# A change to a kernel

A Trainium2 kernel in raw Bass. Each change is traced through the code before it is run; then its result is given, and at the end why.

## The kernel

This version passes the check below. Parts that the changes do not touch are left out, as marked.

~~~python
from contextlib import ExitStack
import concourse.bass as bass
from concourse import mybir
ALU = mybir.AluOpType
ACT = mybir.ActivationFunctionType
AX = mybir.AxisListType
F32 = mybir.dt.float32
I32 = mybir.dt.int32
F16 = mybir.dt.float16
U32 = mybir.dt.uint32
P = 128
MASKED = -1e30
# ... lines 13 to 20 left out
    def __init__(self, sem, n, past=None):
        self.sem, self.n, self.past = sem, n, n if past is None else past
    def now(self, i, k=None):
        return i * self.n + (self.past + (self.n if k is None else k))
    def before(self, i, k=None):
# ... lines 26 to 30 left out
def bass_gnn_ffn_stack(nc, x, adj, adj_t, wq, wk, wv, wo, gate_w, routed_w, w1, att_src1, att_dst1, b1,
                       w2, att_src2, att_dst2, b2, expert_w, expert_b, mixer_w, mixer_b, out):
    B, N, D = x.shape
    NT = N // P
    KD = D // P
# ... lines 36 to 38 left out
    NE = gate_w.shape[2]
    H1, F1 = att_src1.shape
    KF = H1 * F1 // P
    EM = expert_w.shape[1]
    STEPS = B // 2
    TT = B * NT
    NTOK = B * N
    TOP = N // NE
    CH = P // NE
    SL = NE * TOP
    ST = SL // P
    QSCALE = float(DK) ** -0.5
    BIG = 2.0 * NTOK
    assert NT == 2 and KD == 2 and HC == 4 and SL == 2 * P and EM == 8 and H1 == 4 and KF == 4
# ... lines 53 to 57 left out
    BM_EQ = BM_IDX + ST
    BM_VAR = BM_EQ + 8 + 2 * ST + 1
    BM_Z, BM_Y, BM_NEW = BM_VAR + ST, BM_VAR + 2 * ST, BM_VAR + 3 * ST
    BM_VAR2 = BM_NEW + 3
    BM_Z2 = BM_VAR2 + 1
    M_CG, M_W2, M_ZT, M_ROUTED, M_SUMMED, M_ZT2 = (SINKHORN_ITERS + n for n in range(1, 7))
    SPLIT_STEPS, W1_STEPS = 8, 11
    XF = H1 * F1
# ... lines 66 to 76 stand in the diff
    with ExitStack() as ctx:
        stage = ctx
        def sb(name, shape, dt=F32):
            return stage.enter_context(nc.sbuf_tensor(name, shape, dt))
# ... lines 81 to 86 left out
        def sem(name):
            return ctx.enter_context(nc.semaphore(name))
# ... lines 89 to 97 left out
        w1_hi, w1_lo = (sb(s, [P, KD, H1 * F1], F16) for s in ("w1_hi", "w1_lo"))
        watt_hi, watt_lo = (sb(s, [P, KD, 2 * H1], F16) for s in ("watt_hi", "watt_lo"))
        w2_sb = sb("w2_sb", [P, KF, D + 2])
        att_b = sb("att_b", [P, 2, H1 * F1])
        att2_b = sb("att2_b", [P, 2, D])
        att_tmp = sb("att_tmp", [P, KD, H1 * F1])
        watt = sb("watt", [P, KD, 2 * H1])
        w1_sb = sb("w1_sb", [P, KD, H1 * F1])
        b1_sb = sb("b1_sb", [64, H1 * F1])
# ... lines 107 to 113 stand in the diff
        ew_lo = sb("ew_lo", [P, KD, EM * D], F16)
        eb_sb = sb("eb_sb", [P, D])
# ... lines 116 to 122 left out
        adj_in = pair("adj_in", [P, NT, N], I32)
# ... lines 124 to 137 left out
        coef = pair("coef", [P, NT, P])
        chunk_base_i = sb("chunk_base_i", [NE, CH * TOP], I32)
# ... lines 140 to 145 stand in the diff
            sb(s, [P, KD, D], F16) for s in ("wq_hi", "wq_lo", "wk_hi", "wk_lo", "wv_hi", "wv_lo"))
        z2T = pair("z2T", [P, 2, KD, N], F16)
# ... lines 148 to 168 left out
        top_at = sb("top_at", [P, TOP], U32)
# ... lines 170 to 176 left out
        tokg = sb("tokg", [P, 2, ST])
        tok_row = sb("tok_row", [P, SL])
        tok_u = sb("tok_u", [P, ST], U32)
        same = sb("same", [P, ST, SL])
        earlier = sb("earlier", [P, ST, SL])
# ... lines 182 to 188 stand in the diff
        yr = sb("yr", [P, ST, D])
        rw_sb = sb("rw_sb", [P, KD, NE, D])
        ew_sb = sb("ew_sb", [P, KD, EM * D])
        zrT_parts = sb("zrT_parts", [P, 2, KD, SL], F16)
# ... lines 193 to 195 left out
        wide = pair("wide", [P, N, H1])
        wide_masked = pair("wide_masked", [P, H1, N])
        relu = pair("relu", [P, H1, N])
# ... lines 199 to 205 left out
        hexp = pair("hexp", [P, H1 * F1])
# ... lines 207 to 242 left out
        ew_loaded = sem("ew_loaded")
        ew_scaled = sem("ew_scaled")
# ... lines 245 to 251 stand in the diff
         o_turned, oT_ready, y_made, x1_ready, gates_made, gates_kept) = (event(s, 2) for s in (
            "mask_ready", "z_ready", "z_turned", "zT_ready", "zT_lo_ready", "var_ready", "rstd_ready", "z2_ready",
# ... lines 254 to 260 left out
        s_step = sem("s_step")
# ... lines 262 to 269 left out
        routed_stored = sem("routed_stored")
        adj_loaded2, xk_loaded2 = ([e.go_on(STEPS) for e in both] for both in (adj_loaded, xk_loaded))
        xl_loaded2 = [e.go_on(STEPS) for e in x1_stored]
        wide_loaded = events2("wide_loaded", 16)
        var_ready2, rstd_ready2, mask_ready2 = (e.go_on(STEPS) for e in (var_ready, rstd_ready, mask_ready))
        adj_used2 = event("adj_used2", 2)
# ... lines 276 to 286 left out
            "logits_made", "shifted", "mexp_done", "coef_ready", "coef_turned", "coefT_ready"))
        experts_made, experts_used = event("experts_made", 18), event("experts_used", 18)
# ... lines 289 to 303 stand in the diff
            return ap.rearrange("(t p) d -> p t d", p=P)
        def apart(eng):
            eng.sem_inc(waits_over, 1)
        @block.sync
        def _(sp):
            def load(i, g):
                sp.dma_start(x_in[g][:, :, :], tiles(x[i * 2 + g])).then_inc(x_loaded[g].sem, 16)
                sp.dma_start(adj_in[g][:, :, :], tiles(adj[i * 2 + g])).then_inc(adj_loaded[g].sem, 16)
            def frame(i, g, has):
                if has(-1) and not has(0):
                    for s in range(ZD):
                        sp.wait_ge(zt_stored[s % 2].sem, zt_stored[s % 2].now(s // 2))
                        sp.dma_start(zt_in[s][:, :, :, :], zt_dram[s]).then_inc(zt_loaded[s], 16)
                if has(1) and has(3):
# ... lines 318 to 320 left out
                    apart(sp)
                    load(*near(i, g, 3))
                if has(-2):
                    rows = bass.ds((i - 1) * (2 * N) + g * N, N)
                    sp.wait_ge(x1_ready.sem, x1_ready.now(i - 1, g + 1))
                    sp.dma_start(tiles(x1_dram[rows, :]), x1[g][:, :, :]).then_inc(x1_stored[g].sem, 16)
                if has(0):
                    sp.dma_start(x_keep[g][:, :, :], tiles(x[i * 2 + g])).then_inc(xk_loaded[g].sem, 16)
                if has(-2):
                    sp.wait_ge(z2T_lo_ready.sem, z2T_lo_ready.now(i - 1, g + 1))
                    sp.dma_start(zt_dram[bass.ds((i - 1) * 2 + g, 1), :, :, :, :].rearrange("b p a c n -> p (b a) c n"),
# ... lines 332 to 334 left out
            for dst, src in ((wq_sb, wq), (wk_sb, wk), (wv_sb, wv), (wo_sb, wo)):
                sp.dma_start(dst[:, :, :], src.rearrange("(c p) n -> p c n", p=P)).then_inc(weights_in, 16)
            sp.dma_start(gw_sb[:, :, :], gate_w[0].rearrange("(c p) n -> p c n", p=P)).then_inc(weights_in, 16)
            sp.dma_start(w1_sb[:, :, :], w1.rearrange("(c p) n -> p c n", p=P)).then_inc(weights1_in, 16)
            for a, src in enumerate((att_src1, att_dst1)):
                sp.dma_start(att_b[:, a, :], src.rearrange("h f -> (h f)").partition_broadcast(P))\
                    .then_inc(weights1_in, 16)
            sp.wait_ge(zeros_ready, 7)
            for a in range(2):
                sp.dma_start(b1_sb[32 * a:32 * a + 1, :], b1.partition_broadcast(1)).then_inc(weights1_in, 16)
            frames(frame, sp)
            for g in range(2):
                sp.wait_ge(x1_stored[g].sem, x1_stored[g].after_all(STEPS))
            sp.wait_ge(gates_kept.sem, gates_kept.after_all(STEPS))
# ... lines 349 to 352 left out
            for dst, src in ((w2_sb[:, :, 0:D], w2.rearrange("(c p) n -> p c n", p=P)),
                             (mw_sb[:, :, :], mixer_w.rearrange("(c p) n -> p c n", p=P)),
                             (att2_b[:, 0, :], att_src2[0].partition_broadcast(P)),
                             (att2_b[:, 1, :], att_dst2[0].partition_broadcast(P)),
                             (b2_b[:, :], b2.partition_broadcast(P)),
                             (mb_b[:, :], mixer_b.partition_broadcast(P)),
                             ):
                sp.dma_start(dst, src).then_inc(weights2_in, 16)
            for a in range(4):
                sp.dma_start(eb_sb[32 * a:32 * a + EM, :], expert_b).then_inc(weights2_in, 16)
            sp.wait_ge(s_step, BM_TOP)
# ... lines 364 to 368 left out
            sp.wait_ge(s_step, BM_SLOT)
            sp.dma_start(slots_dram.rearrange("w e k -> e w k"), slot[:, :, :]).then_inc(s_dma2, 16)
            sp.wait_ge(s_dma2, 5 * 16)
            flat = slots_dram.rearrange("w e k -> w (e k)")
            for w in range(2):
# ... lines 374 to 387 stand in the diff
                j, h = near(i, g, 1)
                p, q = near(i, g, -1)
                if has(3):
                    if has(1):
                        sp.wait_ge(masked_ready.sem, masked_ready.now(j, 2 * h + 2))
                    load_wide(j + 1, h)
                if has(1):
                    if has(-1):
                        sp.wait_ge(x2_ready.sem, x2_ready.now(p, q + 1))
                    sp.dma_start(x_keep[h][:, :, :], tiles(x1_dram[bass.ds((j * 2 + h) * N, N), :]))\
# ... lines 398 to 401 left out
                if has(-2):
                    sp.wait_ge(experts_used.sem, experts_used.now(i - 1, 9 * g + 9))
                    sp.dma_start(tiles(out[(i - 1) * 2 + g]), acc[g][:, :, :]).then_inc(out_stored[g].sem, 16)
                if has(2) and has(4):
                    sp.wait_ge(adj_used2.sem, adj_used2.now(i + 1, g + 1))
                    load_adj(i + 2, g)
# ... lines 408 to 418 stand in the diff
        def _(pool):
            for e in events:
# ... lines 421 to 424 left out
            nc.gpsimd.affine_select(out=ident[:, :], in_=ident[:, :], compare_op=ALU.not_equal, fill=1.0, base=0,
                                    pattern=[[-1, P]], channel_multiplier=1).then_inc(s_pool, 1)
            pool.wait_ge(s_pool, 3)
            nc.gpsimd.iota(chunk_base_i[:, :], pattern=[[TT // CH * P, CH], [0, TOP]], base=0,
                           channel_multiplier=0).then_inc(s_pool, 1)
            nc.gpsimd.iota(spare_i[:, :], pattern=[[P, ST]], base=NTOK, channel_multiplier=1).then_inc(s_pool, 1)
# ... lines 431 to 435 left out
            def inverse_root(i, g, k, ready, done):
                pool.wait_ge(ready[g].sem, ready[g].now(i, k))
                nc.gpsimd.tensor_tensor(rstd[g][:, :], var[g][:, :], minus_half[:, :], ALU.pow)\
                    .then_inc(done[g].sem, 1)
            def inverse_root1(i, g, ready, done):
                pool.wait_ge(ready.sem, ready.now(i, g + 1))
                nc.gpsimd.tensor_tensor(rstd[g][:, :], var[g][:, :], minus_half[:, :], ALU.pow).then_inc(done.sem, 1)
            def frame(i, g, has):
                if has(1):
# ... lines 445 to 449 left out
                    apart(pool)
                    nc.gpsimd.tensor_scalar(mask_nm[h][:, :, :], adj_in[h][:, :, :], 0.0, MASKED,
                                            ALU.is_equal, ALU.mult).then_inc(mask_ready.sem, 1)
# ... lines 453 to 456 left out
            frames(frame, pool)
            pool.wait_ge(s_step, BM_COLMAX)
            nc.gpsimd.partition_all_reduce(colmax[:, :], col[:, :], P, bass.bass_isa.ReduceOp.max)\
                .then_inc(s_pool, 1)
            pool.wait_ge(ew_scaled, 8)
            pool.wait_ge(s_step, BM_CG + 1)
            nc.gpsimd.tensor_tensor(ew_lo[:, :, :], ew_sb[:, :, :], ew_hi[:, :, :], ALU.subtract)\
                .then_inc(weights2_ready, 1)
            pool.wait_ge(s_step, BM_IDX)
            for g in range(2):
                pool.wait_ge(x1_stored[g].sem, x1_stored[g].after_all(STEPS))
            for a in range(ST):
                nc.gpsimd.indirect_dma_start(out=xg[:, a, :], out_offset=None, in_=x1_dram[0:NTOK, :],
                                             in_offset=bass.IndirectOffsetOnAxis(ap=tok_u[:, a:a + 1], axis=0))\
                    .then_inc(s_dma, 16)
            pool.wait_ge(s_step, BM_EQ)
            for a in range(ST):
                nc.gpsimd.affine_select(out=earlier[:, a, :], in_=same[:, a, :], compare_op=ALU.is_gt, fill=0.0,
                                        base=a * P, pattern=[[-1, SL]], channel_multiplier=1)\
# ... lines 476 to 481 stand in the diff
                                             out_offset=bass.IndirectOffsetOnAxis(ap=dest_u[:, a:a + 1], axis=0))\
# ... lines 483 to 498 stand in the diff
                if has(-1):
                    inverse_root1(p, q, var_ready2, rstd_ready2)
                if has(0):
                    pool.wait_ge(wide2_kept.sem, wide2_kept.now(i, g + 1))
                    if has(-1):
                        pool.wait_ge(negmax2_ready.sem, negmax2_ready.now(p, q + 1))
# ... lines 505 to 522 stand in the diff
                            pool.wait_ge(wide_loaded[g].sem, wide_loaded[g].now(i + 1))
                            apart(pool)
                        if has(1):
                            pool.wait_ge(negmax_ready.sem, negmax_ready.now(j, 2 * h + k + 1))
# ... lines 527 to 532 stand in the diff
            def keep_probs(i, g, u):
                for h in range(2):
                    n = 8 * g + 2 * u + h + 1
# ... lines 536 to 561 stand in the diff
                def unit_exps(u):
                    act.wait_ge(max_ready.sem, max_ready.now(i, 4 * g + u + 1))
                    for k in range(4):
# ... lines 565 to 573 left out
                if has(-1):
                    keep_probs(p, q, 3)
                    if not has(0):
                        keep_xl(0)
                elif has(-2):
                    keep_xl(1)
# ... lines 580 to 604 left out
            frames(frame, act)
            def scale_experts(c, a):
                part = slice(a * (EM * D // 2), (a + 1) * (EM * D // 2))
# ... lines 608 to 614 stand in the diff
                keep_xl(n)
                if 7 <= n < 11:
                    if n == 7:
                        act.wait_ge(ew_loaded, 16)
# ... lines 619 to 625 stand in the diff
                p, q = near(i, g, -1)
                def keep_probsT(k):
# ... lines 628 to 630 left out
                def exps(k):
                    act.wait_ge(negmax_ready.sem, negmax_ready.now(j, 2 * h + k + 1))
                    for n in range(H1):
# ... lines 634 to 637 left out
                def norm(k):
                    act.wait_ge(rinv_ready.sem, rinv_ready.now(j, 2 * h + k + 1))
                    for n in range(H1):
# ... lines 641 to 649 left out
                def relus(k):
                    act.wait_ge(masked_ready.sem, masked_ready.now(j, 2 * h + k + 1))
                    act.wait_ge(xl_loaded2[h].sem, xl_loaded2[h].now(j))
                    for n in range(H1):
                        at = XF + H1 + n
                        ins = nc.scalar.activation(relu[k][:, n, :], wide_masked[k][:, n, :], ACT.Relu,
                                                   bias=xl[h][:, k, at:at + 1], scale=STEEP)
                    ins.then_inc(relu_done.sem, 1)
                if has(0):
# ... lines 659 to 668 stand in the diff
                        .then_inc(z3_hi_ready.sem, 1)
                if has(0):
# ... lines 671 to 710 left out
            frames(frame2, act)
        @block.tensor
        def _(pe):
            def transposes(dst, src, ident_=ident):
                for c in range(KD):
                    for t in range(NT):
                        ins = nc.tensor.transpose(dst[:, c, t * P:t * P + P], src[:, t, c * P:c * P + P],
# ... lines 718 to 725 left out
            def split_product(dst, lhs, rhs):
                n = 0
                for a, b in ((0, 0), (0, 1), (1, 0)):
                    for c in range(KD):
# ... lines 730 to 739 stand in the diff
                    for c in range(KD):
                        nc.tensor.matmul(big[b][:, t, :], zt[:, a, c, t * P:t * P + P], w[:, c, :],
                                         start=False, stop=(m == 5))
                        m += 1
                split_product(turn[b][:, t * 2 * H1:t * 2 * H1 + 2 * H1], lambda a, c: zt[:, a, c, t * P:t * P + P],
                              lambda b, c: (watt_hi, watt_lo)[b][:, c, :]).then_inc(half_made, 1)
            def halves(first, count):
                for k in range(first, first + count):
# ... lines 748 to 754 stand in the diff
                p, q = near(i, g, -1)
                def scores(u):
# ... lines 757 to 830 left out
                if has(-1):
                    values(p, q, 3)
                    if not has(0):
                        pe.wait_ge(setup_step, SPLIT_STEPS + W1_STEPS)
                        pe.wait_ge(max_ready.sem, max_ready.after_all(STEPS))
                        halves(0, 2)
                elif has(-2):
                    halves(2, 2)
# ... lines 839 to 866 left out
            frames(frame, pe)
            k = halves(4, 2)
            for n in range(SINKHORN_ITERS):
                pe.wait_ge(s_step, BM_G0 + 4 * n + 1)
                nc.tensor.matmul(work[1][:, 0:NE], ones[:, :], col[:, :], start=True, stop=True).then_inc(s_mm, 1)
                k = halves(k, 2)
            pe.wait_ge(s_step, BM_CG)
# ... lines 874 to 876 left out
            k = halves(k, 16)
            pe.wait_ge(setup_step, SPLIT_STEPS + W1_STEPS + 4)
            product(work[1][:, 0:D + 2], lambda c: ones[:, :], lambda c: w2_sb[:, c, :], KF).then_inc(s_mm, 1)
            k = halves(k, 2 * ZT_AT - k)
            pe.wait_ge(s_step, BM_Z)
# ... lines 882 to 889 left out
            pe.wait_ge(s_step, BM_Y)
            for a in range(ST):
# ... lines 892 to 903 stand in the diff
                j, h = near(i, g, 1)
                p, q = near(i, g, -1)
                def expert(cg, u):
                    t, two = u % 2, u // 2
                    n = 0
                    for w, zt in ((ew_hi, z3_hi), (ew_hi, z3_lo), (ew_lo, z3_hi)):
                        for c in range(KD):
                            ins = nc.tensor.matmul(bank[t], zt[cg][:, c, t * P:t * P + P],
# ... lines 912 to 927 left out
                def first_layer(a):
                    for n in range(2 * a, 2 * a + 2):
                        ins = product(work2(a)[:, n % 2, :].rearrange("p (k d) -> p k d", k=NT),
                                      lambda m: xl[g][:, m, n * F1:n * F1 + F1],
# ... lines 932 to 955 left out
                if has(0):
                    pe.wait_ge(turn_kept2.sem, turn_kept2.now(i, 4 * g + 4))
                    pe.wait_ge(xl_loaded2[g].sem, xl_loaded2[g].now(i))
# ... lines 959 to 968 left out
                if has(-1):
                    pe.wait_ge(z3_hi_ready.sem, z3_hi_ready.now(p, q + 1))
                    pe.wait_ge(z3_lo_ready.sem, z3_lo_ready.now(p, q + 1))
                    for t in range(NT):
                        n = 0
                        for w, zt in ((mw_hi, z3_hi), (mw_hi, z3_lo), (mw_lo, z3_hi)):
                            for c in range(KD):
                                ins = nc.tensor.matmul(spare_bank[0][:, t * EM:t * EM + EM],
                                                       zt[q][:, c, t * P:t * P + P],
# ... lines 978 to 1015 left out
            frames(frame2, pe)
        @block.vector
        def _(v):
# ... lines 1019 to 1035 left out
            def moments(link, g, src, ready):
                for t in range(NT):
                    ins = nc.vector.bn_stats(stats[g][:, t, :], src[:, t, :])
                link(ins)
                apart(v)
# ... lines 1041 to 1044 left out
            def normalise(g, dst, src, done):
                for t in range(NT):
                    ins = nc.vector.tensor_scalar(dst[:, t, :], src[:, t, :], mv[g][:, t, 0:1],
                                                  rstd[g][:, t:t + 1], ALU.subtract, ALU.mult)
                ins.then_inc(done, 1)
            def low_part(lo, src, hi, scale):
                return nc.vector.scalar_tensor_tensor(out=lo, in0=src, scalar=scale, in1=hi, op0=ALU.mult,
                                                      op1=ALU.subtract)
            def split_weights():
                v.wait_ge(weights_in, 5 * 16)
                for n, (full, hi, lo) in enumerate(((wq_sb, wq_hi, wq_lo), (wk_sb, wk_hi, wk_lo),
                                                    (wv_sb, wv_hi, wv_lo), (gw_sb, gw_hi, gw_lo))):
                    nc.vector.tensor_scalar(hi[:, :, :], full[:, :, :], SPLIT, None, ALU.mult).then_inc(setup_step, 1)
                    v.wait_ge(setup_step, 2 * n + 1)
                    low_part(lo[:, :, :], full[:, :, :], hi[:, :, :], SPLIT).then_inc(setup_step, 1)
            done = [0]
            def setup(ins):
                done[0] += 1
                ins.then_inc(setup_step, 1)
                v.wait_ge(setup_step, SPLIT_STEPS + done[0])
            def parts(full, hi, lo):
                setup(nc.vector.tensor_scalar(hi[:, :, :], full[:, :, :], SPLIT, None, ALU.mult))
                setup(nc.vector.scalar_tensor_tensor(out=lo[:, :, :], in0=full[:, :, :], scalar=SPLIT,
                                                     in1=hi[:, :, :], op0=ALU.mult, op1=ALU.subtract))
            def split_first_layer():
                v.wait_ge(setup_step, SPLIT_STEPS)
                v.wait_ge(weights1_in, 5 * 16)
                for a in range(2):
                    setup(nc.vector.tensor_tensor(att_tmp[:, :, :], w1_sb[:, :, :],
                                                  att_b[:, a, :].unsqueeze(1).broadcast_to([P, KD, H1 * F1]), ALU.mult))
                    setup(nc.vector.tensor_reduce(watt[:, :, a * H1:a * H1 + H1],
# ... lines 1076 to 1080 left out
                setup(nc.vector.tensor_scalar(b1_parts[:, :], b1_sb[:, :], SPLIT, None, ALU.mult))
                setup(nc.vector.scalar_tensor_tensor(out=b1_parts[32:64, :], in0=b1_sb[32:64, :], scalar=SPLIT,
                                                     in1=b1_parts[32:64, :], op0=ALU.mult, op1=ALU.subtract))
                assert done[0] == W1_STEPS
# ... lines 1085 to 1092 left out
            def frame(i, g, has):
# ... lines 1094 to 1097 left out
                def row_max1(u):
# ... lines 1099 to 1106 left out
                    apart(v)
                    for k in range(HC):
                        ins = nc.vector.tensor_tensor_reduce(masked[u % 2][:, k, :],
                                                             big4(0 if u == 0 else 1)[:, k, :],
                                                             mask_nm[g][:, k % 2, :], -1.0, -2 * MASKED,
# ... lines 1112 to 1122 left out
                if has(-2):
# ... lines 1124 to 1126 left out
                    nc.vector.scalar_tensor_tensor(out=x1[g][:, :, :], in0=work2(g), scalar=1 / (SPLIT * PROB_SPLIT),
                                                   in1=x_keep[g][:, :, :], op0=ALU.mult, op1=ALU.add)\
# ... lines 1129 to 1147 left out
                if has(-1):
# ... lines 1149 to 1152 left out
                    nc.vector.scalar_tensor_tensor(
# ... lines 1154 to 1156 left out
                        op0=ALU.max, op1=ALU.mult).then_inc(o_ready.sem, 1)
# ... lines 1158 to 1165 left out
                if has(-2):
                    v.wait_ge(gates_made.sem, gates_made.now(i - 1, g + 1))
                    nc.vector.tensor_scalar(gates[:, bass.ds((i - 1) * (2 * NT) + g * NT, NT), :],
                                            work[g][:, 0:NT * NE].rearrange("p (t e) -> p t e", e=NE),
                                            GATE_FLOOR * SPLIT ** 2, SPLIT ** -2, ALU.max, ALU.mult)\
# ... lines 1171 to 1178 left out
            frames(frame, v)
            step = [0]
            def chain(ins):
                step[0] += 1
                ins.then_inc(s_step, 1)
                v.wait_ge(s_step, step[0])
            def w2_att(a):
                tmp = att_tmp[:, :, :].rearrange("p c (h f) -> p (c h) f", f=D)
                setup(nc.vector.tensor_tensor(tmp, w2_sb[:, :, 0:D],
                                              att2_b[:, a, :].unsqueeze(1).broadcast_to([P, KF, D]), ALU.mult))
                setup(nc.vector.tensor_reduce(w2_sb[:, :, D + a], tmp, AX.X, ALU.add))
            def mixer_parts():
# ... lines 1191 to 1193 left out
                setup(nc.vector.tensor_scalar(steep_shift[:, :], steep_shift[:, :], -STEEP, None, ALU.mult))
                setup(nc.vector.tensor_scalar(eb_parts[:, :], eb_sb[:, :], SPLIT, None, ALU.mult))
                for at in (32, 96):
                    setup(nc.vector.scalar_tensor_tensor(out=eb_parts[at:at + 32, :], in0=eb_sb[at:at + 32, :],
                                                         scalar=SPLIT, in1=eb_parts[at:at + 32, :], op0=ALU.mult,
                                                         op1=ALU.subtract))
                parts(mw_sb, mw_hi, mw_lo)
            v.wait_ge(gates_kept.sem, gates_kept.after_all(STEPS))
            for g in range(2):
                v.wait_ge(x1_stored[g].sem, x1_stored[g].after_all(STEPS))
# ... lines 1204 to 1208 left out
            chain(nc.vector.tensor_tensor(gates[:, :, :], gates[:, :, :],
                                          col[:, :].unsqueeze(1).broadcast_to([P, TT, NE]), ALU.mult))
            assert step[0] == BM_G0
            for n in range(SINKHORN_ITERS):
# ... lines 1213 to 1215 left out
                ins = nc.vector.tensor_tensor(gates[:, :, :], gates[:, :, :],
                                              col[:, :].unsqueeze(1).broadcast_to([P, TT, NE]), ALU.mult)
# ... lines 1218 to 1223 left out
                if n < SINKHORN_ITERS - 1:
                    chain(nc.vector.tensor_tensor(gates[:, :, :], gates[:, :, :],
                                                  rowi[:, :].unsqueeze(2).broadcast_to([P, TT, NE]), ALU.mult))
            chain(nc.vector.tensor_tensor(whole[:, :, :], gates[:, :, :],
                                          row[:, :].unsqueeze(2).broadcast_to([P, TT, NE]), ALU.is_ge))
            chain(nc.vector.tensor_tensor(gates[:, :, :], gates[:, :, :],
                                          rowi[:, :].unsqueeze(2).broadcast_to([P, TT, NE]), ALU.mult))
# ... lines 1231 to 1251 left out
            chain(nc.vector.tensor_scalar(over[:, :], cand[:, :], 0.5, BIG, ALU.is_gt, ALU.mult))
# ... lines 1253 to 1255 left out
            chain(nc.vector.tensor_scalar(over[:, :], over[:, :], float(NTOK), None, ALU.add))
            chain(nc.vector.scalar_tensor_tensor(out=over[:, :], in0=cand2[:, :], scalar=-1.0, in1=over[:, :],
                                                 op0=ALU.is_equal, op1=ALU.mult))
# ... lines 1259 to 1262 left out
            chain(nc.vector.scalar_tensor_tensor(out=slot[:, 0, :], in0=slot[:, 1, :], scalar=BIG, in1=top2[:, :],
                                                 op0=ALU.mult, op1=ALU.subtract))
            chain(nc.vector.tensor_scalar(slot[:, 0, :], slot[:, 0, :], float(NTOK), None, ALU.add))
# ... lines 1266 to 1271 left out
            for a in range(ST):
# ... lines 1273 to 1280 left out
            chain(nc.vector.tensor_tensor(dest[:, :], dest[:, :], dup[:, :], ALU.mult))
            chain(nc.vector.tensor_tensor(dest[:, :], dest[:, :], tokg[:, 0, :], ALU.add))
            chain(nc.vector.tensor_copy(dest_u[:, :], dest[:, :]))
            v.wait_ge(s_dma, 32)
            for a in range(ST):
# ... lines 1286 to 1290 left out
            for a in range(ST):
                chain(nc.vector.tensor_scalar(zr[:, a, :], xg[:, a, :], mv[0][:, a, 0:1], rstd[0][:, a:a + 1],
                                              ALU.subtract, ALU.mult))
            assert step[0] == BM_Z
            v.wait_ge(s_mm, M_ROUTED)
            for a in range(ST):
                chain(nc.vector.tensor_scalar(yr[:, a, :], work[1][:, a * D:a * D + D], tokg[:, 1, a:a + 1], None,
                                              ALU.mult))
            assert step[0] == BM_Y
            v.wait_ge(s_mm, M_SUMMED)
            for a in range(ST):
                chain(nc.vector.scalar_tensor_tensor(out=xg[:, a, :], in0=work[0][:, a * D:a * D + D],
                                                     scalar=times[:, a:a + 1], in1=xg[:, a, :],
                                                     op0=ALU.mult, op1=ALU.add))
# ... lines 1305 to 1320 left out
            low_part(zrT_parts[:, 1, :, :], work2(0), zrT_parts[:, 0, :, :], SPLIT).then_inc(routed_low, 1)
            def frame2(i, g, has):
# ... lines 1323 to 1472 left out
~~~

## The check

Each version is built for the chip and then run in the instruction-level simulator with its race detector on. The run must end, and the outputs must be finite and agree with the reference within bounds. A version can fail by a data race, a semaphore race, a deadlock, NaN or inf, wrong values, a read of memory that it has not written, or a refusal by the build. The simulator fills memory that was never written with NaN and refuses most reads of bytes that still belong to an earlier tile.

## Change 1, to the kernel above

~~~diff
--- before.py
+++ after.py
@@ -66,11 +66,14 @@
     XW = XF + 2 * H1
     ZD, XD = 4, 4
     ZT_AT = 25
+    LATE = 27
     P_BASE, P_COLMAX, P_EARLIER, P_RSTD, P_RSTD2 = 7, 8, 8 + ST, 9 + ST, 10 + ST
     x1_dram = nc.dram_tensor("x1_dram", (NTOK + SL, D), F32, kind="Internal").ap()
     zt_dram = nc.dram_tensor("zt_dram", (B, P, 2, KD, N), F16, kind="Internal").ap()
     xl_dram = nc.dram_tensor("xl_dram", (NTOK + SL, H1 * F1 + 2 * H1), F32, kind="Internal").ap()
     asrc_dram = nc.dram_tensor("asrc_dram", (NTOK + SL, H1), F32, kind="Internal").ap()
+    xl_late = nc.dram_tensor("xl_late", (NTOK + SL, XW), F32, kind="Internal").ap()
+    asrc_late = nc.dram_tensor("asrc_late", (NTOK + SL, H1), F32, kind="Internal").ap()
     cand_v_dram = nc.dram_tensor("cand_v_dram", (P, TOP), F32, kind="Internal").ap()
     cand_i_dram = nc.dram_tensor("cand_i_dram", (P, TOP), F32, kind="Internal").ap()
     slots_dram = nc.dram_tensor("slots_dram", (2, NE, TOP), F32, kind="Internal").ap()
@@ -107,7 +110,7 @@
         b1_parts = sb("b1_parts", [64, H1 * F1], F16)
         ones_split = sb("ones_split", [64, P], F16)
         zt_in = [sb(f"zt_in_{s}", [P, 2, KD, N], F16) for s in range(ZD)]
-        xl = [sb(f"xl_{s}", [P, NT, XW]) for s in range(XD)]
+        xl = [sb(f"xl_{s}", [P, NT, XW]) for s in range(XD + 1)]
         mask_ds = pair("mask_ds", [P, NT, N])
         b2_b = sb("b2_b", [P, D])
         ew_hi = sb("ew_hi", [P, KD, EM * D], F16)
@@ -140,6 +143,7 @@
         chunk_base = sb("chunk_base", [NE, CH * TOP])
         spare_i = sb("spare_i", [P, ST], I32)
         spare = sb("spare", [P, ST])
+        dest_u = sb("dest_u", [P, ST], U32)
         stage = ExitStack()
         wq_sb, wk_sb, wv_sb = (sb(s, [P, KD, D]) for s in ("wq_sb", "wk_sb", "wv_sb"))
         wq_hi, wq_lo, wk_hi, wk_lo, wv_hi, wv_lo = (
@@ -182,7 +186,6 @@
         times = sb("times", [P, ST])
         dup = sb("dup", [P, ST])
         dest = sb("dest", [P, ST])
-        dest_u = sb("dest_u", [P, ST], U32)
         xg = sb("xg", [P, ST, D])
         zr = sb("zr", [P, ST, D])
         zrT = sb("zrT", [P, KD, SL])
@@ -245,7 +248,9 @@
         x_loaded, adj_loaded, xk_loaded = (events2(s, 16) for s in ("x_loaded", "adj_loaded", "xk_loaded"))
         x1_stored, zt_stored = events2("x1_stored", 16), events2("zt_stored", 16)
         zt_loaded = [sem(f"zt_loaded_{s}") for s in range(ZD)]
-        xl_stored = [sem(f"xl_stored_{s}") for s in range(XD)]
+        xl_stored = [sem(f"xl_stored_{s}") for s in range(XD + 1)]
+        asrc_scattered = sem("asrc_scattered")
+        late_scattered = sem("late_scattered")
         half_made, xl_kept = sem("half_made"), sem("xl_kept")
         (mask_ready, z_ready, z_turned, zT_ready, zT_lo_ready, var_ready, rstd_ready, z2_ready, z2_turned, z2T_ready,
          z2T_lo_ready, var2_ready, rstd2_ready, qk_made, q_kept, v_made, v_hi_kept, v_lo_kept, o_made, o_ready,
@@ -289,15 +294,19 @@
         LINKS_B = 19
         vec_link2 = vec_link.go_on(STEPS + 2, 2 * LINKS_B)
         out_stored = [e.go_on(STEPS) for e in zt_stored]
+        def at_slot(k):
+            return k % XD if k <= LATE else (2, XD)[(k - LATE - 1) % 2]
+        def used_slot(k):
+            return sum(n != LATE and at_slot(n) == at_slot(k) for n in range(k))
         def near(i, g, d):
             return i + (g + d) // 2, (g + d) % 2
-        def frames(frame, eng):
+        def frames(frame, eng, loops=STEPS - 3):
             for f in range(-2, 2):
                 frame(f // 2, f % 2, lambda d, f=f: 0 <= f + d < B)
-            with eng.Fori(0, STEPS - 3) as r:
+            with eng.Fori(0, loops) as r:
                 for g in range(2):
                     frame(r + 1, g, lambda d: True)
-            for f in range(B - 4, B + 2):
+            for f in range(2 * loops + 2, B + 2):
                 frame(f // 2, f % 2, lambda d, f=f: 0 <= f + d < B)
         block = ctx.enter_context(nc.Block())
         def tiles(ap):
@@ -374,14 +383,17 @@
                 sp.dma_start(tokg[:, w, :], flat[w].rearrange("(a p) -> p a", p=P),
                              allow_slow_non_contiguous=True).then_inc(s_dma2, 16)
             sp.dma_start(tok_row[:, :], flat[0].partition_broadcast(P)).then_inc(s_dma2, 16)
+            def is_late(i, g):
+                return isinstance(i, int) and 2 * i + g >= LATE
             def load_xl(i, g):
-                sp.dma_start(xl[g][:, :, :], tiles(xl_dram[bass.ds((i * 2 + g) * N, N), :]))\
-                    .then_inc(xl_loaded2[g].sem, 16)
-            def load_wide(i, g, even=0):
-                rows = bass.ds((i * 2 + g) * N, N)
+                rows = (xl_late if is_late(i, g) else xl_dram)[bass.ds((i * 2 + g) * N, N), :]
+                sp.dma_start(xl[g][:, :, :], tiles(rows)).then_inc(xl_loaded2[g].sem, 16)
+            def load_wide(i, g):
+                if is_late(i, g):
+                    sp.wait_ge(late_scattered, 4 * 16)
+                rows = (asrc_late if is_late(i, g) else asrc_dram)[bass.ds((i * 2 + g) * N, N), :]
                 sp.dma_start(wide[g][:, :, :].rearrange("p n h -> p (n h)"),
-                             asrc_dram[rows, :].rearrange("n h -> (n h)").partition_broadcast(P))\
-                    .then_inc(wide_loaded[g].sem, 16)
+                             rows.rearrange("n h -> (n h)").partition_broadcast(P)).then_inc(wide_loaded[g].sem, 16)
             def load_adj(i, g):
                 sp.dma_start(adj_in[g][:, :, :], tiles(adj_t[i * 2 + g])).then_inc(adj_loaded2[g].sem, 16)
             def frame2(i, g, has):
@@ -408,11 +420,12 @@
             sp.wait_ge(mask_ready.sem, mask_ready.after_all(STEPS))
             for g in range(2):
                 load_adj(0, g)
-            sp.wait_ge(routed_stored, 96)
+            sp.wait_ge(asrc_scattered, 32)
             load_wide(0, 0)
+            sp.wait_ge(routed_stored, 64)
             for g in range(2):
                 load_xl(0, g)
-            frames(frame2, sp)
+            frames(frame2, sp, (LATE - 5) // 2)
             for g in range(2):
                 sp.wait_ge(out_stored[g].sem, out_stored[g].after_all(STEPS))
         @block.gpsimd
@@ -476,6 +489,20 @@
                     .then_inc(s_pool, 1)
             pool.wait_ge(s_step, BM_VAR)
             nc.gpsimd.tensor_tensor(rstd[0][:, :], var[0][:, :], minus_half[:, :], ALU.pow).then_inc(s_pool, 1)
+            def edge_mask(i, g):
+                pool.wait_ge(adj_loaded2[g].sem, adj_loaded2[g].now(i))
+                apart(pool)
+                nc.gpsimd.tensor_scalar(mask_ds[g][:, :, :], adj_in[g][:, :, :], 0.0, MASKED,
+                                        ALU.is_le, ALU.mult).then_inc(adj_used2.sem, 1)
+                pool.wait_ge(adj_used2.sem, adj_used2.now(i, g + 1))
+                apart(pool)
+                nc.gpsimd.affine_select(out=mask_ds[g][:, :, :], in_=mask_ds[g][:, :, :],
+                                        compare_op=ALU.not_equal, fill=0.0, base=0,
+                                        pattern=[[P, NT], [-1, N]], channel_multiplier=1)\
+                    .then_inc(mask_ready2.sem, 1)
+            pool.wait_ge(s_step, BM_Z)
+            for g in range(2):
+                edge_mask(0, g)
             pool.wait_ge(s_step, BM_NEW)
             for a in range(ST):
                 nc.gpsimd.indirect_dma_start(out=x1_dram, in_=xg[:, a, :], in_offset=None,
@@ -483,16 +510,20 @@
                     .then_inc(routed_stored, 16)
             pool.wait_ge(s_step, BM_VAR2)
             nc.gpsimd.tensor_tensor(rstd[0][:, :], var[0][:, :], minus_half[:, :], ALU.pow).then_inc(s_pool, 1)
+            def scatter(rows_dram, src, done):
+                for a in range(ST):
+                    nc.gpsimd.indirect_dma_start(out=rows_dram, in_=src(a), in_offset=None,
+                                                 out_offset=bass.IndirectOffsetOnAxis(ap=dest_u[:, a:a + 1], axis=0))\
+                        .then_inc(done, 16)
+            def routed_rows(a):
+                return xl[at_slot(LATE)][:, a, :]
+            def routed_terms(a):
+                return xl[at_slot(LATE)][:, a, XF:XF + H1]
             for s in range(XD):
-                pool.wait_ge(xl_stored[s], 32 * (B // XD))
-            pool.wait_ge(xl_kept, B + 1)
-            for a in range(ST):
-                nc.gpsimd.indirect_dma_start(out=xl_dram, in_=xl[B % XD][:, a, :], in_offset=None,
-                                             out_offset=bass.IndirectOffsetOnAxis(ap=dest_u[:, a:a + 1], axis=0))\
-                    .then_inc(routed_stored, 16)
-                nc.gpsimd.indirect_dma_start(out=asrc_dram, in_=xl[B % XD][:, a, XF:XF + H1], in_offset=None,
-                                             out_offset=bass.IndirectOffsetOnAxis(ap=dest_u[:, a:a + 1], axis=0))\
-                    .then_inc(routed_stored, 16)
+                pool.wait_ge(xl_stored[s], 32 * sum(at_slot(k) == s for k in range(LATE)))
+            pool.wait_ge(xl_kept, LATE + 1)
+            scatter(asrc_dram, routed_terms, asrc_scattered)
+            scatter(xl_dram, routed_rows, routed_stored)
             def frame2(i, g, has):
                 j, h = near(i, g, 1)
                 p, q = near(i, g, -1)
@@ -505,18 +536,9 @@
                     nc.gpsimd.tensor_tensor(masked2[:, :, :], wide2[:, :].unsqueeze(1).broadcast_to([P, NT, N]),
                                             mask_ds[g][:, :, :], ALU.add).then_inc(masked2_ready.sem, 1)
                 if has(2):
-                    pool.wait_ge(adj_loaded2[g].sem, adj_loaded2[g].now(i + 1))
                     if has(0):
                         pool.wait_ge(masked2_ready.sem, masked2_ready.now(i, g + 1))
-                    apart(pool)
-                    nc.gpsimd.tensor_scalar(mask_ds[g][:, :, :], adj_in[g][:, :, :], 0.0, MASKED,
-                                            ALU.is_le, ALU.mult).then_inc(adj_used2.sem, 1)
-                    pool.wait_ge(adj_used2.sem, adj_used2.now(i + 1, g + 1))
-                    apart(pool)
-                    nc.gpsimd.affine_select(out=mask_ds[g][:, :, :], in_=mask_ds[g][:, :, :],
-                                            compare_op=ALU.not_equal, fill=0.0, base=0,
-                                            pattern=[[P, NT], [-1, N]], channel_multiplier=1)\
-                        .then_inc(mask_ready2.sem, 1)
+                        edge_mask(i + 1, g)
                     for k in range(NT):
                         if k == 0:
                             pool.wait_ge(mask_ready2.sem, mask_ready2.now(i + 1, g + 1))
@@ -527,6 +549,11 @@
                         nc.gpsimd.tensor_tensor(wide_masked[k][:, :, :], wide[g][:, :, :].rearrange("p n h -> p h n"),
                                                 mask_ds[g][:, k, :].unsqueeze(1).broadcast_to([P, H1, N]), ALU.add)\
                             .then_inc(masked_ready.sem, 1)
+                    if has(1) and not has(0):
+                        for s in {at_slot(k) for k in range(LATE + 1, B + 1)}:
+                            pool.wait_ge(xl_stored[s], 32 * sum(k != LATE and at_slot(k) == s for k in range(B + 1)))
+                        scatter(xl_late, routed_rows, late_scattered)
+                        scatter(asrc_late, routed_terms, late_scattered)
             frames(frame2, pool)
         @block.scalar
         def _(act):
@@ -536,26 +563,30 @@
                     act.wait_ge(turn_made.sem, turn_made.now(i, n))
                     nc.scalar.activation(probsT_hi[u % 2][:, 2 * h:2 * h + 2, :, :], turned(h),
                                          ACT.Copy, scale=PROB_SPLIT).then_inc(turn_kept_a.sem, 1)
-            def keep_xl(n):
-                s, b = n % XD, n % 2
-                if n >= XD:
-                    act.wait_ge(xl_stored[s], 32 * (n // XD))
+            def keep_xl(k):
+                s, b = at_slot(k), k % 2
+                n = k if k < LATE else k - 1
+                if used_slot(k):
+                    act.wait_ge(xl_stored[s], 32 * used_slot(k))
                 for t in range(NT):
-                    act.wait_ge(half_made, 2 * n + t + 1)
+                    act.wait_ge(half_made, 2 * k + t + 1)
                     nc.scalar.activation(xl[s][:, t, 0:XF], big[b][:, t, :], ACT.Copy, scale=SPLIT ** -2)
                 made = turn[b][:, 0:NT * 2 * H1].rearrange("p (t h) -> p t h", h=2 * H1)
                 nc.scalar.activation(xl[s][:, :, XF:XF + H1], made[:, :, 0:H1], ACT.Copy, scale=SPLIT ** -2)
                 nc.scalar.activation(xl[s][:, :, XF + H1:XW], made[:, :, H1:2 * H1], ACT.Copy,
                                      scale=STEEP / SPLIT ** 2).then_inc(xl_kept, 1)
+                if k == LATE:
+                    return
                 if n + ZD < B:
                     m = n + ZD
                     act.wait_ge(zt_stored[m % 2].sem, zt_stored[m % 2].now(m // 2))
                     nc.scalar.dma_start(zt_in[m % ZD][:, :, :, :], zt_dram[m]).then_inc(zt_loaded[m % ZD], 16)
-                if n < B:
-                    act.wait_ge(xl_kept, n + 1)
-                    nc.scalar.dma_start(tiles(xl_dram[n * N:n * N + N, :]), xl[s][:, :, :]).then_inc(xl_stored[s], 16)
-                    nc.scalar.dma_start(tiles(asrc_dram[n * N:n * N + N, :]), xl[s][:, :, XF:XF + H1])\
-                        .then_inc(xl_stored[s], 16)
+                rows = slice(n * N, n * N + N)
+                act.wait_ge(xl_kept, k + 1)
+                nc.scalar.dma_start(tiles((xl_late if n >= LATE else xl_dram)[rows, :]), xl[s][:, :, :])\
+                    .then_inc(xl_stored[s], 16)
+                nc.scalar.dma_start(tiles((asrc_late if n >= LATE else asrc_dram)[rows, :]), xl[s][:, :, XF:XF + H1])\
+                    .then_inc(xl_stored[s], 16)
             def frame(i, g, has):
                 j, h = near(i, g, 1)
                 p, q = near(i, g, -1)
@@ -608,7 +639,7 @@
                 nc.scalar.activation(ew_sb[:, c, part], ew_sb[:, c, part], ACT.Copy, scale=SPLIT).then_inc(ew_scaled, 1)
                 act.wait_ge(ew_scaled, 2 * (2 * c + a) + 1)
                 nc.scalar.copy(ew_hi[:, c, part], ew_sb[:, c, part]).then_inc(ew_scaled, 1)
-            for n in range(2, B):
+            for n in range(2, LATE):
                 if n == ZT_AT:
                     act.wait_ge(s_mm, M_ZT)
                     nc.scalar.copy(zrT[:, :, :], work2(0)).then_inc(s_all, 1)
@@ -619,7 +650,8 @@
                     scale_experts((n - 7) // 2, (n - 7) % 2)
             act.wait_ge(s_mm, M_ZT2)
             nc.scalar.activation(zrT_parts[:, 0, :, :], work2(0), ACT.Copy, scale=SPLIT).then_inc(s_all, 1)
-            keep_xl(B)
+            for k in range(LATE, B - 1):
+                keep_xl(k)
             act.wait_ge(weights2_ready, 2)
             def frame2(i, g, has):
                 j, h = near(i, g, 1)
@@ -659,10 +691,14 @@
                     keep_probsT(0)
                 if has(1):
                     relus(0)
+                    if not has(0):
+                        keep_xl(B - 1)
                 if has(0):
                     keep_probsT(1)
                 if has(1):
                     relus(1)
+                    if not has(0):
+                        keep_xl(B)
                 if has(-1):
                     act.wait_ge(z3_turned.sem, z3_turned.now(p, q + 1))
                     nc.scalar.activation(z3_hi[q][:, :, :], spare2(1), ACT.Copy, scale=SPLIT)\
@@ -730,10 +766,10 @@
                         ins = nc.tensor.matmul(dst, lhs(a, c), rhs(b, c), start=(n == 0), stop=(n == 3 * KD - 1))
                         n += 1
                 return ins
-            def half(n, t, zt):
-                b = n % 2
-                if t == 0 and n >= 2:
-                    pe.wait_ge(xl_kept, n - 1)
+            def half(k, t, zt):
+                b = k % 2
+                if t == 0 and k >= 2:
+                    pe.wait_ge(xl_kept, k - 1)
                 nc.tensor.matmul(big[b][:, t, :], ones_split[:, :], b1_parts[:, :], start=True, stop=False)
                 m = 0
                 for a, w in ((0, w1_hi), (0, w1_lo), (1, w1_hi)):
@@ -748,7 +784,7 @@
                     n, t = k // 2, k % 2
                     if t == 0:
                         pe.wait_ge(zt_loaded[n % ZD], 16 * (n // ZD + 1))
-                    half(n, t, zt_in[n % ZD])
+                    half(n if n < LATE else n + 1, t, zt_in[n % ZD])
                 return first + count
             def frame(i, g, has):
                 j, h = near(i, g, 1)
@@ -892,12 +928,14 @@
                 ins = product(work[0][:, a * D:a * D + D], lambda c: same[:, c, a * P:a * P + P],
                               lambda c: yr[:, c, :], ST)
             ins.then_inc(s_mm, 1)
-            k = halves(k, 2 * B - k)
+            k = halves(k, 2 * LATE - k)
             pe.wait_ge(s_step, BM_Z2)
             transposes(work2(0), zr).then_inc(s_mm, 1)
             pe.wait_ge(routed_low, 1)
             for t in range(NT):
-                half(B, t, zrT_parts)
+                half(LATE, t, zrT_parts)
+            halves(k, 2 * B - k)
+            pe.wait_ge(xl_kept, B + 1)
             pe.wait_ge(weights2_ready, 2)
             pe.wait_ge(weights2_in, 10 * 16)
             def frame2(i, g, has):
~~~

### Trace

1. Hunks in order.
 - Constants and DRAM: `LATE = 27`; new `xl_late`, `asrc_late`.
 - SBUF: `xl` grows to `XD + 1` = 5 tiles; `dest_u` moves to before `stage = ExitStack()`.
 - Semaphores: a fifth `xl_stored`, plus `asrc_scattered`, `late_scattered`.
 - Helpers: `at_slot`, `used_slot`; `frames` gets `loops`.
 - SP: `is_late`, `load_xl`, `load_wide` pick a DRAM table; `load_wide(0, 0)` waits on `asrc_scattered`; `routed_stored` 96 becomes 64; `frames(frame2, sp, (LATE - 5) // 2)`.
 - Pool: `edge_mask` for frames 0 and 1 moves ahead of the routed scatter; scatters are split, with a late pair in frame2.
 - ACT: `keep_xl` is renumbered, with its last two calls inside frame2.
 - PE: `half(LATE)` stands in the middle; new wait `xl_kept, B + 1`.

2. Numbers. B is not printed; B = 32 is used as a worked value (STEPS = 16), and the formulas are kept. `at_slot` gives k%4 up to 27, so 27 uses slot 3. Then 28, 29, 30, 31, 32 use 2, 4, 2, 4, 2. Slot 3 is not rewritten after 27, and slots 0 and 1 are not touched after 25.

3. Do PE and ACT agree on numbering? PE runs halves 0 to 26 as k, then `half(LATE, t, zrT_parts)`, then tokens 27 to 31 as halves 28 to 32. ACT runs `range(2, LATE)`, then 27 to 30, then 31 and 32 in frame2. `half_made` reaches 2k+2 after half k in both numberings. PSUM parity is `k % 2` on both sides: 27 uses big[1], 28 big[0]. `pe.wait_ge(xl_kept, k - 1)` before half 28 asks for 27, so k = 26 has left big[0]. Numbers agree.

4. zt_in. `n = k if k < LATE else k - 1`; k = 27 returns before the load, and k = 28 (n = 27) loads m = 31. Slot 3 receives tokens 3, 7, ..., 31, eight loads, and PE waits 16*(31//4+1) = 128. The load follows `half_made` for the same token's two halves, so the old contents are no longer needed.

5. xl_stored counts. Before LATE the stores per slot are 7, 7, 7, 6. `pool.wait_ge(xl_stored[s], 32 * sum(...))` asks for 224, 224, 224, 192. Can k = 28's stores meet the wait for 224 on slot 2 in place of k = 26's? `keep_xl(28)` first waits `32 * used_slot(28)` = 224, so they are not issued until the earlier ones have landed. Late waits: slot 2 needs 7+3 = 10 stores, 320; slot 4 needs 2, 64. k = 27 stores nothing and is excluded by `k != LATE`. Every wait demands both DMAs of a pair in full.

6. Deadlock between PE's `pe.wait_ge(xl_kept, B + 1)` and ACT's frame2? At f = -1 ACT does relus(0), keep_xl(31), relus(1), keep_xl(32). Those need `asrc_scattered` 32 and `routed_stored` 64, both issued after `xl_kept` 28. keep_xl(31) needs half 31, which waits `xl_kept` 30; half 32 waits 31, given by keep_xl(30) and earlier. No printed link requires PE's frame2 first.

7. Pool at f = -1 waits `negmax_ready.now(j, 2 * h + k + 1)` for frame 0, fed by relus through Vector, then for the late stores. ACT's relu(1) and keep_xl(32) do not need Pool's f = -1. Vector's frame2 lines are left out, so its exact order cannot be checked.

8. Late loads. SP's loop has 11 trips, frames 2 to 23; its largest wide load is 23+3 = 26. From f = 24 on the indices are Python ints, so `isinstance(i, int)` holds and frame 27 is the first late one. The tail runs `range(24, 34)`, so no frame is lost. `load_wide` waits `late_scattered` 64 = four scatters. `load_xl`'s call is left out; xl[g] is shared by frames two apart and used at has(1) and has(0), so its load should fall after that frame's wide load.

9. DRAM contents. Early rows: dense stores to xl_dram, then routed scatter. Late rows: dense stores to xl_late, then `scatter(xl_late, ...)` after all late dense stores. `dest_u` names all destinations, so each table also gets rows of the other range; those are not read there. Rows read from a late table are all written densely first.

10. `dest_u` and xl[3] at the late scatter. `dest_u` is now outside the staged memory, so third-stage tiles cannot cover it. Slot 3 is written only by keep_xl(27), covered by `pool.wait_ge(xl_kept, LATE + 1)`. Tile space grows by 2*520*4 = 4160 bytes for xl; the total cannot be formed from the printed allocations.

11. edge_mask early. It waits `adj_loaded2[g].now(0)`, loaded by SP after `mask_ready.after_all(STEPS)` and before any scatter wait, so no cycle. `mask_ready2` continues that semaphore, and its first increment needs the adj load that follows SP's wait, so SP's wait cannot be met by it. Frames 0 and 1 skip the frame2 call through `if has(0)`; each frame is masked once. The affine_select still follows `adj_used2`, and the first reader waits `mask_ready2`.

12. Removed ordering. Earlier, `load_wide(0, 0)` followed all 96 of `routed_stored`, including the x1 scatter that reads xg. Now it follows only `asrc_scattered`. The DMA page says issue order on one queue does not order completions, but also that when a later descriptor completes, an earlier one on that engine's queue has finished reading; the asrc scatters follow the x1 scatters on Pool's queue, so the xg read is likely over when wide[0] and then wide_masked are written. Does staged memory put those over xg? wide[0] is 4096 bytes and wide_masked lies 8192 to 16384 bytes past wide's start. xg comes after many second-stage tiles, among them tok_row, same and earlier, about 5 KiB by themselves, plus tiles in left-out lines. Stage boundaries and those sizes are not printed, so an overlap cannot be shown. The layout remains open. relu is safe either way: relus wait `xl_loaded2`, which follows `routed_stored` 64.

13. Other second-stage readers before wide[0] is written. Vector's last printed operation raises `routed_low`; PE's half(27) waits for it, ACT's keep waits for that, and Pool's scatter waits for `xl_kept`. Vector, PE and ACT uses are therefore closed by that chain.

14. Weighing. Slot counts, numbering, late tables and wait chains all come out consistent, with no fault certain on any schedule. The riskiest new access is the late scatter's read of `dest_u` and xl[3], closed by the moved allocation and by `at_slot` never returning 3 after LATE. The unproved place is step 12, the byte layout. The forecast is a pass, with that reservation.

Verdict before the run: it passes the check (chance of passing: 64 in 100).

### Result

The version passed the check. It also gave the right result on a Trainium2 chip.

## Why change 1 passed

A near version read memory that it had not written, or went out of bounds:

~~~text
RuntimeError: Attempt to read data for sbuf tensor dest_u (id: 141) accessed memory that's potentially conflicting with
  - relu_1 (line 83, 
~~~

From that version to this one:

~~~diff
--- before.py
+++ after.py
@@ -144,4 +144,5 @@
         spare_i = sb("spare_i", [P, ST], I32)
         spare = sb("spare", [P, ST])
+        dest_u = sb("dest_u", [P, ST], U32)
         stage = ExitStack()
         wq_sb, wk_sb, wv_sb = (sb(s, [P, KD, D]) for s in ("wq_sb", "wk_sb", "wv_sb"))
@@ -186,5 +187,4 @@
         dup = sb("dup", [P, ST])
         dest = sb("dest", [P, ST])
-        dest_u = sb("dest_u", [P, ST], U32)
         xg = sb("xg", [P, ST, D])
         zr = sb("zr", [P, ST, D])
~~~

The easiest place to break is the late scatter. `scatter(xl_late, routed_rows, late_scattered)` and its partner read `dest_u` inside `frame2`, after third-stage tiles are in use. The order is fixed by the code: on ACT `keep_xl(B)` follows `relus(1)`, and Pool waits for all late stores, that one among them, before it scatters. So `relu[1]` is written before the late scatter reads its indices.

`dest_u` survives because `dest_u = sb("dest_u", [P, ST], U32)` now stands before `stage = ExitStack()`, where `stage` is still `ctx`. The near version differs only in that line's place: it declared `dest_u` among the second-stage tiles. Its message names a read of `dest_u` conflicting with `relu_1`; the reader is likely the late scatter, which the message does not name. The rule, that most reads of bytes that still belong to an earlier tile are refused, comes from the check and the message.

In the earlier kernel the old place was safe: all scatters came before `frame2`, and `sp.wait_ge(routed_stored, 96)` held back the wide and `xl` loads that the relus need.

The scattered rows are kept by `at_slot`: slot 3 is not rewritten after `LATE`.

The trace in hindsight. The forecast was right. Step 10 decided it, naming `dest_u` and the stage that reuses its bytes. Step 10 also says "Slot 3 is written only by keep_xl(27)": calls 3, 7, 11, 15, 19 and 23 write it too; 27 is the last. Step 6 says "both issued after `xl_kept` 28": of `routed_stored`'s 64, the x1 scatters' 32 are issued earlier, after `BM_NEW`; its conclusion stands.

Steps 7 and 8 leaned on left-out Vector lines and the left-out `load_xl` call, and the counts used B = 32, a worked value. Step 12's doubt, the x1 scatter's read of `xg` against the earlier wide load, drew no report from the race detector; the chip run shows right output once, and the byte layout stays unprinted.

To carry over. When a DMA is moved later into a stage whose tiles reuse freed space, check that its offset operand, as well as its data, is allocated outside the freed stage.
